# A change to a kernel

A Trainium2 kernel in raw Bass. Each change is traced through the code before it is run; then its result is given, and at the end why.

## The inputs

From the reference program:

~~~python
kernel_name = 'mk_decoder_postln_d1_seqx_r8_0e14db'
~~~

The reference program's inputs, by name, type and shape:

~~~text
x: float32 [32, 56, 128]
ctx_1024: float32 [32, 1500, 128]
L0_attn_w_attn: float32 [128, 384]
L0_attn_b_attn: float32 [384]
L0_attn_w_proj: float32 [128, 128]
L0_attn_b_proj: float32 [128]
L0_xattn_wq: float32 [128, 128]
L0_xattn_wk: float32 [128, 128]
L0_xattn_wv: float32 [128, 128]
L0_xattn_wo: float32 [128, 128]
L0_xattn_rel_bias: float32 [32, 16]
L0_ffn_w1_w: float32 [512, 128]
L0_ffn_w1_s: float32 [512]
L0_ffn_w2_w: float32 [512, 128]
L0_ffn_w2_s: float32 [512]
L0_ffn_h1_w: float32 [512, 512]
L0_ffn_h1_s: float32 [512]
L0_ffn_h2_w: float32 [512, 512]
L0_ffn_h2_s: float32 [512]
L0_ffn_w3_w: float32 [128, 512]
L0_ffn_w3_s: float32 [128]
~~~

## The kernel

This version passes the check below. Parts that the changes do not touch are left out, as marked.

~~~python
from contextlib import ExitStack
import numpy as np
import concourse.bass as bass
from concourse import mybir
F32 = mybir.dt.float32
BF16 = mybir.dt.bfloat16
ALU = mybir.AluOpType
ACT = mybir.ActivationFunctionType
AX = mybir.AxisListType
B, T, C, S = 32, 56, 128, 1500
H, DH = 16, 8
HID = 512
P = 128
EPS = 1e-5
TOK = B * T
GB = 8
NG = B // GB
GT = GB * T
TT = 2 * T
NTG = GT // TT
PAIRS = H // 2
SLOTS = 6
KRUNS = (3, 2, 1)
QPART = (0, 0, 0, 1, 1, 2)
ROWS = 2 * SLOTS * DH
C_ROW = ROWS
M_ROW = ROWS + 3
AUG = ROWS + 6
HT = H * T
HALF = HT // 2
ST = -(-S // P)
CH = 500
NCH = S // CH
RING = 3
BODY = 6
TRIPS = 4
NEAR = 146
URANGE = NEAR + T - 1
VG = 6
A_COLS, B_COLS = 3 * T, 2 * T
PIECES = 5
MASKED = -10000000000.0
LOWEST = -3.0e38
def st_rows(j):
    return min(P, S - j * P)
class Shared:
    pass
def stack_k(sp, d, m, u, signal):
    r = u % RING
    for a in range(2):
        row = a * SLOTS * DH
        for parts in KRUNS:
# ... lines 53 to 58 stand in the diff
        sb = lambda n, sh, dt=F32: ctx.enter_context(nc.sbuf_tensor(n, sh, dt))
        xt = m.xh[:, 0, :]
        qt, kt, at, qrest = (m.xh[:, i, :].rearrange("p (g n) -> p g n", g=NG) for i in (1, 2, 3, 4))
        res = m.x1[:, :, :].rearrange("p (g i) c -> p g i c", g=NG)
        wqkv, wproj, wq = sb("wqkv", [C, 3 * C]), sb("wproj", [C, C]), sb("wq", [C, C])
        bqk, bv, bproj, mask = sb("bqk", [C, 2]), sb("bv", [T, C]), sb("bproj", [TT, C]), sb("mask", [T, T])
        v = sb("v", [T, NG, GB, C])
        sc = sb("sc", [T, NG, GB, T])
        x1t = qt
        pt = at[0:T, :, :]
        smx, ssum, srec = sb("smx", [T, NG, GB]), sb("ssum", [T, NG, GB]), sb("srec", [T, NG, GB])
        stats, mv = sb("stats", [TT, NG, NTG, 6]), sb("mv", [TT, NG, NTG, 2])
        sd, rstd = sb("sd", [TT, NG, NTG]), sb("rstd", [TT, NG, NTG])
        qpart = sb("qpart", [C, 3, TOK], BF16)
        eps = sb("eps", [TT, 1])
# ... lines 74 to 80 stand in the diff
        ps = ctx.enter_context(nc.psum_tensor("sa_ps", [P, 8, 512], F32))
        s_ld, s_xn = sem("ld"), sem("xn")
        s_q, s_k, s_v, s_qe, s_ke, s_ve = (sem(n) for n in ("q", "k", "v", "qe", "ke", "ve"))
# ... lines 84 to 98 stand in the diff
            sp.dma_start(rel[:, :], d["rel_bias"]).then_inc(s_ur, 16)
            sp.dma_start(onehot[:, :], d["onehot"]).then_inc(s_ur, 16)
            sp.dma_start(wk[:, :], d["wk"]).then_inc(s_wk, 16)
            sp.dma_start(ctxt[0], d["ctxT"][0:C, :]).then_inc(s_cx[0], 16)
            for dst, src in ((wqkv, d["w_attn"]), (bqk, d["b_qk"]), (wproj, d["w_proj"]),
                             (wq, d["wq"]), (mask, d["mask"])):
                sp.dma_start(dst[:, :], src).then_inc(s_ld, 16)
            sp.dma_start(xt, d["xT"]).then_inc(s_ld, 16)
            sp.dma_start(bv[:, :], d["b_v"].broadcast_to([T, C])).then_inc(s_ld, 16)
            sp.dma_start(bproj[:, :], d["b_proj"].broadcast_to([TT, C])).then_inc(s_ld, 16)
            sp.dma_start(m.ident[:, :], d["ident"]).then_inc(s_ld, 16)
            sp.dma_start(m.x1[:, :, :], d["x"].rearrange("(i p) c -> p i c", p=TT)).then_inc(s_xn, 16)
            sp.dma_start(far[:, :], d["rel_bias"][31:32, :]).then_inc(s_far, 16)
            sp.wait_ge(s_ue, 1)
# ... lines 113 to 120 stand in the diff
                             c_parts[:, :, :]).then_inc(s_kz, 16)
            sp.wait_ge(s_ud, 16)
            skewed = d["skew"].rearrange("(p a) t u -> a p (t u)", a=2)
# ... lines 124 to 126 left out
            for n in range(RING):
# ... lines 128 to 132 left out
                sp.wait_ge(s_kw, 48 * (n + 1))
                stack_k(sp, d, m, n, s_kl)
            for g in range(NG):
# ... lines 136 to 143 stand in the diff
        def _(pool):
            nc.gpsimd.memset(m.qst[:, :, :, :], 0.0).then_inc(s_mem, 1)
            nc.gpsimd.memset(ones[:, :], 1.0).then_inc(s_mem, 1)
            nc.gpsimd.memset(eps[:, :], EPS).then_inc(s_xb, 1)
            for n in range(RING):
# ... lines 149 to 154 left out
                if n == 0:
                    pool.wait_ge(s_ld, NLD)
                    pool.wait_ge(s_xn, 16)
                    nc.gpsimd.tensor_tensor(m.x1[:, :, :], m.x1[:, :, :],
                                            bproj[:, :].unsqueeze(1).broadcast_to([TT, NG * NTG, C]),
                                            ALU.add).then_inc(s_xb, 1)
                    pool.wait_ge(s_xb, 2)
            pool.wait_ge(s_kr, 3 * RING)
            nc.gpsimd.memset(m.vals[:, :, :, :], 1.0).then_inc(s_mem, 1)
        @block.tensor
        def _(pe):
# ... lines 166 to 174 stand in the diff
                    for c in range(NCH):
                        if 3 * n + c >= 2:
# ... lines 177 to 186 stand in the diff
                        pe.wait_ge(s_nte, 2 * i)
                    for p in range(4):
                        cols = slice(p * TT, (p + 1) * TT)
                        nc.tensor.transpose(ps[:, 2, cols], m.near_nat[:, 4 * i + p, 0:P], m.ident[0:TT, 0:TT])
                        mm = nc.tensor.transpose(ps[0:NEAR - P, 3, cols], m.near_nat[:, 4 * i + p, P:NEAR],
                                                 m.ident[0:TT, 0:TT])
                    mm.then_inc(s_nt, 1)
                if st == 0:
# ... lines 195 to 198 left out
                    xg = xt[:, g * GT:(g + 1) * GT]
                    nc.tensor.matmul(ps[:, 0, 0:GT], wqkv[:, 0:C], xg, start=True, stop=True).then_inc(s_q, 1)
                    nc.tensor.matmul(ps[:, 1, 0:GT], wqkv[:, C:2 * C], xg, start=True, stop=True).then_inc(s_k, 1)
                    for b in range(GB):
                        mm = nc.tensor.matmul(ps[0:T, 2 + b // 4, (b % 4) * C:(b % 4 + 1) * C],
                                              xt[:, g * GT + b * T:g * GT + (b + 1) * T], wqkv[:, 2 * C:3 * C],
                                              start=True, stop=True)
                    mm.then_inc(s_v, 1)
                if st == 1:
# ... lines 208 to 211 left out
                    for b in range(GB):
                        mm = nc.tensor.matmul(ps[0:T, 4, b * T:(b + 1) * T], qt[:, g, b * T:(b + 1) * T],
                                              kt[:, g, b * T:(b + 1) * T], start=True, stop=True)
                    mm.then_inc(s_s, 1)
                if st == 2:
# ... lines 217 to 221 left out
                    for b in range(GB):
                        mm = nc.tensor.transpose(ps[0:T, 5, b * T:(b + 1) * T], sc[:, g, b, :], m.ident[0:T, 0:T])
                    mm.then_inc(s_pt, 1)
                if st == 3:
# ... lines 226 to 231 left out
                    for b in range(GB):
                        mm = nc.tensor.matmul(ps[:, 6, b * T:(b + 1) * T], v[:, g, b, :],
                                              pt[:, g, b * T:(b + 1) * T], start=True, stop=True)
                    mm.then_inc(s_o, 1)
                if st == 4:
                    pe.wait_ge(s_oe, g + 1)
                    if g:
                        pe.wait_ge(s_ye, g)
                    for i in range(NTG):
                        mm = nc.tensor.matmul(ps[0:TT, 7, i * C:(i + 1) * C], at[:, g, i * TT:(i + 1) * TT],
                                              wproj[:, :], start=True, stop=True)
                    mm.then_inc(s_y, 1)
                if st == 5:
# ... lines 245 to 248 left out
                    for i in range(NTG):
                        mm = nc.tensor.transpose(ps[:, 5, i * TT:(i + 1) * TT], m.x1[:, g * NTG + i, :],
                                                 m.ident[0:TT, 0:TT])
                    mm.then_inc(s_x1t, 1)
                if st == 6:
                    pe.wait_ge(s_x1e, g + 1)
                    pe.wait_ge(s_sm, NG)
                    if g:
                        pe.wait_ge(s_qr, g)
# ... lines 258 to 266 stand in the diff
                    for c in range(NCH):
                        act.wait_ge(s_kp, 3 * n + c + 1)
# ... lines 269 to 275 stand in the diff
                    nc.scalar.activation(qt[:, g, :], ps[:, 0, 0:GT], ACT.Identity, bias=bqk[:, 0:1]).then_inc(s_qe, 1)
                if st == 1:
                    act.wait_ge(s_sub, g + 1)
                    nc.scalar.activation(sc[:, g, :, :], sc[:, g, :, :], ACT.Exp).then_inc(s_e, 1)
                if st == 3:
                    act.wait_ge(s_o, g + 1)
                    nc.scalar.copy(at[:, g, :], ps[:, 6, 0:GT]).then_inc(s_oe, 1)
                if st == 4:
                    act.wait_ge(s_var, g + 1)
                    act.wait_ge(s_xb, 1)
                    nc.scalar.activation(sd[:, g, :], mv[:, g, :, 1], ACT.Sqrt, bias=eps[:, 0:1]).then_inc(s_sd, 1)
                if st == 5:
                    act.wait_ge(s_x1t, g + 1)
                    nc.scalar.copy(x1t[:, g, :], ps[:, 5, 0:GT]).then_inc(s_x1e, 1)
                if st == 6:
                    act.wait_ge(s_qx, g + 1)
                    nc.scalar.copy(qpart[:, 0, g * GT:(g + 1) * GT], ps[:, 4, 0:GT]).then_inc(s_q1, 1)
        @block.vector
        def _(dve):
            count = [0]
            def link(ins):
                count[0] += 1
                ins.then_inc(s_ch, 1)
                dve.wait_ge(s_ch, count[0])
# ... lines 300 to 307 stand in the diff
                    nc.vector.tensor_tensor(far_left[:, :], far[:, :], far_part[:, 0, :], ALU.subtract).then_inc(s_fp, 1)
                    dve.wait_ge(s_fp, 2)
                    nc.vector.tensor_copy(far_part[:, 1, :], far_left[:, :]).then_inc(s_fp, 1)
                    dve.wait_ge(s_fp, 3)
                    nc.vector.tensor_tensor(far_part[:, 2, :], far_left[:, :], far_part[:, 1, :],
                                            ALU.subtract).then_inc(s_fd, 1)
                    dve.wait_ge(s_fd, 1)
# ... lines 315 to 326 stand in the diff
                    dve.wait_ge(s_k, g + 1)
                    nc.vector.tensor_scalar(kt[:, g, :], ps[:, 1, 0:GT], bqk[:, 1:2], None, ALU.add).then_inc(s_ke, 1)
                    dve.wait_ge(s_v, g + 1)
                    nc.vector.tensor_tensor(v[:, g, :, :], ps[0:T, 2:4, :].rearrange("p a (b c) -> p (a b) c", b=4),
                                            bv[:, :].unsqueeze(1).broadcast_to([T, GB, C]), ALU.add).then_inc(s_ve, 1)
                if st == 1:
                    dve.wait_ge(s_s, g + 1)
                    nc.vector.scalar_tensor_tensor(
                        out=scg, in0=ps[0:T, 4, 0:GT].rearrange("p (b s) -> p b s", b=GB), scalar=float(C) ** -0.5,
                        in1=mask[:, :].unsqueeze(1).broadcast_to([T, GB, T]), op0=ALU.mult, op1=ALU.add).then_inc(s_sm, 1)
                    dve.wait_ge(s_sm, g + 1)
                    link(nc.vector.tensor_reduce(smx[:, g, :], scg, AX.X, ALU.max))
                    nc.vector.tensor_tensor(scg, scg, bc(smx), ALU.subtract).then_inc(s_sub, 1)
                if st == 2:
                    dve.wait_ge(s_e, g + 1)
# ... lines 342 to 347 stand in the diff
                    dve.wait_ge(s_y, g + 1)
                    dve.wait_ge(s_xb, 2)
                    nc.vector.tensor_tensor(res[:, g, :, :].rearrange("p i c -> p (i c)"), ps[0:TT, 7, :],
                                            res[:, g, :, :].rearrange("p i c -> p (i c)"),
                                            ALU.add).then_inc(s_ye, 1)
                    dve.wait_ge(s_ye, g + 1)
                    for i in range(NTG):
                        ins = nc.vector.bn_stats(stats[:, g, i, :], res[:, g, i, :])
                    link(ins)
# ... lines 357 to 362 stand in the diff
                        ins = nc.vector.tensor_scalar(m.x1[:, g * NTG + i, :], res[:, g, i, :], mv[:, g, i, 0:1],
                                                      rstd[:, g, i:i + 1], ALU.subtract, ALU.mult)
                    ins.then_inc(s_x1, 1)
                if st == 6:
                    q = lambda i: qpart[:, i, g * GT:(g + 1) * GT]
                    dve.wait_ge(s_q1, g + 1)
                    nc.vector.tensor_tensor(qrest[:, g, :], ps[:, 4, 0:GT], q(0), ALU.subtract).then_inc(s_qr, 1)
                    dve.wait_ge(s_qr, g + 1)
                    link(nc.vector.tensor_copy(q(1), qrest[:, g, :]))
                    nc.vector.tensor_tensor(q(2), qrest[:, g, :], q(1), ALU.subtract).then_inc(s_q3, 1)
def cross_attention_block(nc, d, m):
    with ExitStack() as ctx:
        sem = lambda n: ctx.enter_context(nc.semaphore("ca_" + n))
        sb = lambda n, sh, dt=F32: ctx.enter_context(nc.sbuf_tensor(n, sh, dt))
        wk, wv = sb("wk", [C, C]), sb("wv", [C, C])
        sel = sb("sel", [P, 2, P])
        ctxt = sb("ctxt", [C, RING, S])
        k_left, kpart = sb("k_left", [C, S]), sb("kpart", [C, 3, S], BF16)
        e_sb = sb("e_sb", [P, RING, HT])
        near_out = sb("near_out", [TT, 2, NEAR])
        cmax, nmax = sb("cmax", [TT, 2, 1 + NCH, PAIRS]), sb("nmax", [TT, PAIRS])
        nmp, nm_left = sb("nmp", [PAIRS, 3, TT], BF16), sb("nm_left", [PAIRS, TT])
        x_sb, den, rec = sb("x_sb", [P, PIECES * T]), sb("den", [P, PIECES * T]), sb("rec", [P, PIECES * T])
        max_ps = ctx.enter_context(nc.psum_tensor("max_ps", [P, 2, 512], F32))
        st_ps = ctx.enter_context(nc.psum_tensor("st_ps", [P, 2, 2, 512], F32))
        pv_ps = ctx.enter_context(nc.psum_tensor("pv_ps", [P, 512], F32))
        misc = ctx.enter_context(nc.psum_tensor("misc", [P, 512], F32))
        s_w = sem("w")
        s_ctx = [sem(f"ctx{r}") for r in range(RING)]
        s_kw, s_q = [sem(f"kw{i}") for i in range(3)], [sem(f"q{r}") for r in range(RING)]
        s_kl = [sem(f"kl{r}") for r in range(RING)]
        s_md = [sem(f"md{r}") for r in range(2)]
        s_mx, s_st, s_kp, s_vp, s_nt, s_pv, s_dn = (sem(n) for n in ("mx", "st", "kp", "vp", "nt", "pv", "dn"))
        s_k1, s_kf, s_k2, s_ve, s_ex, s_xr, s_nr, s_dr = (
            sem(n) for n in ("k1", "kf", "k2", "ve", "ex", "xr", "nr", "dr"))
        s_kr, s_k3, s_np = sem("kr"), sem("k3"), sem("np")
        s_mr, s_nb, s_nm, s_rc, s_xh = (sem(n) for n in ("mr", "nb", "nm", "rc", "xh"))
        block = ctx.enter_context(nc.Block())
# ... lines 401 to 412 left out
        def filled(g, n, ring, step):
            return BODY // ring * step * g + step * (n // ring + 1)
        def later(g, n):
            return not isinstance(g, int) or RING <= n < B
        def wait(eng, s, v):
            if not isinstance(v, int) or v > 0:
                eng.wait_ge(s, v)
        def live(g, n):
            return not isinstance(g, int) or 0 <= n < B
        FIRST = -2
        M0 = 6
        CHUNKS = PAIRS * NCH
# ... lines 425 to 427 left out
        def max_items(g, u, j):
            for i in range(2):
                lag, n = (1, 2 * (j + ST - M0) + i) if j < M0 else (2, 2 * (j - M0) + i)
                if live(g, u + lag):
                    yield lag, n, n // PAIRS, n % PAIRS
        def misc_user(g, u, j):
            user = MISC.get(j)
            return user if user and (later if user[0] == "k" else live)(g, u + user[2]) else None
        def misc_free(pe, g, u, j):
            for back in range(1, 4 * ST):
                uu, jj = u + (j - back) // ST, (j - back) % ST
                user = misc_user(g, uu, jj)
                if user:
                    kind, part, lag = user
                    n = batch(g, uu + lag)
                    if kind == "k":
                        pe.wait_ge(s_kf, 3 * (n - RING) + part + 1)
                    elif kind == "v":
                        pe.wait_ge(s_ve, 3 * n + part + 1)
                    else:
                        pe.wait_ge(s_dr if kind == "den" else s_nr, n + 1)
# ... lines 449 to 455 stand in the diff
                wait(pe, s_ex, batch(g, u) * ST + j - 1)
                K = st_rows(j)
                for p in range(PAIRS):
                    mm = nc.tensor.matmul(st_ps[0:K, j % 2, p // 4, (p % 4) * TT:(p % 4 + 1) * TT],
                                          m.kst[0:AUG, u % RING, p, j * P:j * P + K],
                                          m.qst[0:AUG, u % RING, p, :],
                                          start=True, stop=True)
                mm.then_inc(s_st, 1)
            def max_chunk(g, u, item):
# ... lines 465 to 472 stand in the diff
                                 m.kst[0:M_ROW, r, p, c * CH:(c + 1) * CH],
                                 start=True, stop=True).then_inc(s_mx, 1)
            def values_a(g, u, j):
                n = batch(g, u)
                wait(pe, s_ex, n * ST + j + 1)
# ... lines 478 to 480 left out
                K = st_rows(j)
                for q in range(4):
                    nc.tensor.matmul(pv_ps[32 * q:32 * q + 32, 0:A_COLS],
                                     m.vals[0:K, u % 2, j, 32 * q:32 * q + 32],
                                     e_sb[0:K, j % RING, q * A_COLS:(q + 1) * A_COLS],
                                     start=(j == 0), stop=(j == ST - 1), skip_group_check=True)
            def values_b(g, u, j):
                K = st_rows(j)
                for i in range(2):
                    q = i + 2 * (j % 2)
                    off = 4 * A_COLS + i * B_COLS
                    mm = nc.tensor.matmul(pv_ps[32 * q:32 * q + 32, A_COLS:A_COLS + B_COLS],
                                          m.vals[0:K, u % 2, j, 32 * (4 + i):32 * (5 + i)],
                                          e_sb[0:K, j % RING, off:off + B_COLS],
                                          start=False, stop=(j >= ST - 2), skip_group_check=True)
                mm.then_inc(s_pv, 1)
            def iteration(g, u):
                for j in range(ST):
                    if live(g, u):
# ... lines 500 to 503 left out
                    pv = (g, u - 1, ST - 2 + j) if j < 2 else (g, u, j - 2)
                    if live(g, pv[1]):
# ... lines 506 to 508 left out
                    if live(g, pv[1]):
                        values_b(*pv)
                    user = misc_user(g, u, j)
# ... lines 512 to 522 stand in the diff
                        for i in range(4):
                            t = 4 * part + i
                            mm = nc.tensor.matmul(misc[0:st_rows(t), i * C:(i + 1) * C],
                                                  ctxt[:, r, t * P:t * P + st_rows(t)], wv[:, :],
                                                  start=True, stop=True)
                        mm.then_inc(s_vp, 1)
                    if kind == "den":
# ... lines 530 to 533 left out
                    if kind == "nmt":
                        pe.wait_ge(s_nm, n + 1)
                        nc.tensor.transpose(misc[0:PAIRS, 0:TT], nmax[:, :], m.ident[0:TT, 0:TT]).then_inc(s_nt, 1)
            run(iteration)(pe)
        @block.vector
        def _(dve):
            def iteration(g, u):
                b = batch(g, u)
                for j in range(ST):
                    if j < 2 and live(g, u):
                        dve.wait_ge(s_st, b * ST + j + 1)
                        if j == 0:
                            t, near = st_ps[:, 0, :, 0:HALF], m.near_t0[:, :].rearrange("p (a c) -> p a c", a=2)
                        else:
                            t = st_ps[0:NEAR - P, 1, :, 0:HALF].rearrange("p a (h t) -> p a h t", t=T)
                            t = t[:, :, :, T - NEAR + P:T]
                            near = m.near_t1[:, :].rearrange("p (a h t) -> p a h t", a=2, t=T)
                            near = near[:, :, :, T - NEAR + P:T]
                        nc.vector.tensor_tensor(t, t, near, ALU.add).then_inc(s_nb, 1)
                    for lag, n, c, p in max_items(g, u, j):
                        dve.wait_ge(s_mx, (b + lag) * CHUNKS + n + 1)
                        r = (u + lag) % 2
# ... lines 556 to 563 left out
                    if j == NM and live(g, u + 1):
# ... lines 565 to 568 left out
                    if live(g, u - 1):
# ... lines 570 to 575 left out
                        if j == XH:
                            dve.wait_ge(s_rc, 2 * b)
                            nc.vector.tensor_tensor(m.xh[:, :, bass.ds((b - 1) * T, T)],
                                                    x_sb[:, :].rearrange("p (i t) -> p i t", i=PIECES),
# ... lines 580 to 583 left out
        def _(act):
# ... lines 585 to 596 left out
            def iteration(g, u):
                b = batch(g, u)
                for j in range(ST):
                    if live(g, u):
# ... lines 601 to 603 left out
                        act.wait_ge(s_st, w + 1)
                        wait(act, s_pv, w - RING + 1)
                        K = st_rows(j)
                        nc.scalar.activation(e_sb[0:K, j % RING, :].rearrange("p (a c) -> p a c", a=2),
                                             st_ps[0:K, j % 2, :, 0:HALF], ACT.Exp).then_inc(s_ex, 1)
                    if j == 1 and live(g, u - 1):
                        act.wait_ge(s_pv, b * ST)
                        wait(act, s_xh, b - 1)
                        nc.scalar.copy(x_sb[:, :], pv_ps[:, 0:PIECES * T]).then_inc(s_xr, 1)
                    user = misc_user(g, u, j)
                    if user:
                        kind, part, lag = user
                        n = batch(g, u + lag)
                        if kind == "k":
                            act.wait_ge(s_kp, 3 * (n - RING) + part + 1)
                            if part == 0:
                                wait(act, s_kw[0], 16 * (n - RING))
                                wait(act, s_k3, n - RING)
                            cols = slice(part * CH, (part + 1) * CH)
                            nc.scalar.copy(kpart[:, 0, cols], misc[:, 0:CH]).then_inc(s_k1, 1)
                            nc.scalar.copy(k_left[:, cols], misc[:, 0:CH]).then_inc(s_kf, 1)
                        if kind == "v":
                            v_copy(n, u + lag, part)
                        if kind == "den":
                            act.wait_ge(s_dn, n + 1)
                            nc.scalar.copy(den[:, :], misc[:, 0:PIECES * T]).then_inc(s_dr, 1)
                        if kind == "nmt":
                            act.wait_ge(s_nt, n + 1)
                            if live(g, u):
                                act.wait_ge(s_md[u % 2], filled(g, u, 2, 48))
                            nc.scalar.copy(nmp[:, 0, :], misc[0:PAIRS, 0:TT])
                            nc.scalar.copy(nm_left[:, :], misc[0:PAIRS, 0:TT]).then_inc(s_nr, 1)
# ... lines 636 to 641 left out
        def _(pool):
            def iteration(g, u):
# ... lines 644 to 648 left out
                if live(g, u + 1):
# ... lines 650 to 667 left out
                    pool.wait_ge(s_k3, b + 1)
            run(iteration)(pool)
        @block.sync
# ... lines 671 to 690 stand in the diff
                if later(g, u + 3):
                    sp.wait_ge(s_k1, 3 * (b + 1))
                    store_k(u + 3, 0)
                if live(g, u + 4):
                    if live(g, u + 1):
# ... lines 696 to 700 left out
                if live(g, u + 1):
                    sp.wait_ge(s_np, 3 * (b + 2))
                    for i in range(3):
                        sp.dma_start(m.qst[M_ROW + i:M_ROW + i + 1, (u + 1) % RING, :, :],
# ... lines 705 to 708 left out
            for dst, src in ((wk, d["wk"]), (wv, d["wv"])):
                sp.dma_start(dst[:, :], src).then_inc(s_w, 16)
            for i in range(2):
# ... lines 712 to 717 stand in the diff
    KC = HID // P
# ... lines 719 to 725 stand in the diff
        res, x2 = sb("f_res", [TT, NG, NTG, C]), sb("x2", [TT, NG, NTG, C])
        stats, mv = sb("f_stats", [TT, NG, NTG, 6]), sb("f_mv", [TT, NG, NTG, 2])
        sd, rstd, eps = sb("f_sd", [TT, NG, NTG]), sb("f_rstd", [TT, NG, NTG]), sb("f_eps", [TT, 1])
        x2t = sb("x2t", [C, NG, GT])
        gate, ha, hb = sb("gate", [P, 2, GT]), sb("ha", [P, KC, NG, GT]), sb("hb", [P, KC, NG, GT])
        y3, out = sb("y3", [TT, 2, NTG, C]), sb("out_sb", [TT, NG, NTG, C])
        ps = ctx.enter_context(nc.psum_tensor("ff_ps", [P, 8, 512], F32))
        s_ld, s_y, s_ye, s_var, s_sd, s_x2, s_t, s_te = (sem(n) for n in ("ld", "y", "ye", "var", "sd", "x2", "t", "te"))
# ... lines 734 to 740 stand in the diff
        items += [("h2", g, o, 0) for g in range(NG) for o in range(KC)]
# ... lines 742 to 755 stand in the diff
                sp.dma_start(dst[:, :, :], d[src].rearrange("(k p) n -> p k n", p=P)).then_inc(s_ld, 16)
            for i in range(4):
                sp.dma_start(scales[:, i, :], d["scales"][i]).then_inc(s_ld, 16)
            sp.dma_start(s3[:, :], d["s3"].broadcast_to([TT, C])).then_inc(s_ld, 16)
            for g in range(NG):
                sp.wait_ge(s_o, g + 1)
                sp.dma_start(d["out"][g * GT:(g + 1) * GT, :].rearrange("(i p) c -> p i c", p=TT),
                             out[:, g, :, :]).then_inc(s_out, 16)
            sp.wait_ge(s_out, 16 * NG)
        @block.gpsimd
        def _(pool):
# ... lines 767 to 780 stand in the diff
                pe.wait_ge(s_x2, g + 1)
                if g:
                    pe.wait_ge(s_te, g)
                for i in range(NTG):
                    mm = nc.tensor.transpose(ps[:, 1, i * TT:(i + 1) * TT], x2[:, g, i, :], m.ident[0:TT, 0:TT])
                mm.then_inc(s_t, 1)
            def product(n):
                kind, g, o, w = items[n]
                free(pe, n)
                if kind == "in":
                    pe.wait_ge(s_te, g + 1)
                    mm = nc.tensor.matmul(ps[:, bank(n), 0:GT], (w1, w2)[w][:, o * P:(o + 1) * P], x2t[:, g, :],
                                          start=True, stop=True)
                else:
                    weights, src, s = (h1, ha, s_u) if kind == "h1" else (h2, hb, s_h1)
                    pe.wait_ge(s, (g + 1) * KC)
                    for k in range(KC):
# ... lines 798 to 813 stand in the diff
                pe.wait_ge(s_h2, (g + 1) * KC)
                if g >= 2:
                    pe.wait_ge(s_y3e, g - 1)
                for i in range(NTG):
                    for k in range(KC):
                        mm = nc.tensor.matmul(ps[0:TT, g % 2, i * C:(i + 1) * C], ha[:, k, g, i * TT:(i + 1) * TT],
                                              w3[:, k, :], start=(k == 0), stop=(k == KC - 1))
# ... lines 821 to 827 stand in the diff
                nc.scalar.activation(sd[:, g, :], mv[:, g, :, 1], ACT.Sqrt, bias=eps[:, 0:1]).then_inc(s_sd, 1)
            def transposed(g):
                act.wait_ge(s_t, g + 1)
# ... lines 831 to 839 stand in the diff
                    if g * KC + o >= 2:
# ... lines 841 to 848 stand in the diff
                        n = number[kind, g, o, 0]
                        act.wait_ge(s_mm, n + 1)
                        nc.scalar.activation(dst[:, o, g, :], ps[:, bank(n), 0:GT], ACT.Gelu,
                                             scale=scales[:, row, o:o + 1]).then_inc(s, 1)
            for g in range(NG):
                deviation(g, NG)
        @block.vector
        def _(dve):
            count = [0]
            def link(ins):
                count[0] += 1
                ins.then_inc(s_ch, 1)
                dve.wait_ge(s_ch, count[0])
            def norm(g, dst, done, last=0):
                for i in range(NTG):
                    ins = nc.vector.bn_stats(stats[:, g, i, :], res[:, g, i, :])
# ... lines 865 to 870 left out
                for i in range(NTG):
                    ins = nc.vector.tensor_scalar(dst[:, g, i, :], res[:, g, i, :], mv[:, g, i, 0:1],
                                                  rstd[:, g, i:i + 1], ALU.subtract, ALU.mult)
# ... lines 874 to 889 stand in the diff
                    dve.wait_ge(s_g, g * KC + o + 1)
                    nc.vector.scalar_tensor_tensor(out=ha[:, o, g, :], in0=ps[:, bank(n), 0:GT],
                                                   scalar=scales[:, 1, o:o + 1], in1=gate[:, o % 2, :],
                                                   op0=ALU.mult, op1=ALU.mult).then_inc(s_u, 1)
            for g in range(NG):
                dve.wait_ge(s_y3, g + 1)
                nc.vector.tensor_tensor(y3[:, g % 2, :, :], ps[0:TT, g % 2, :].rearrange("p (i c) -> p i c", i=NTG),
                                        s3[:, :].unsqueeze(1).broadcast_to([TT, NTG, C]), ALU.mult).then_inc(s_y3e, 1)
                dve.wait_ge(s_y3e, g + 1)
                link(nc.vector.tensor_tensor(res[:, g, :, :], y3[:, g % 2, :, :], x2[:, g, :, :], ALU.add))
                norm(g, out, s_o, NG)
def build(nc, d):
# ... lines 902 to 907 stand in the diff
        with ExitStack() as inner:
            ib = lambda n, sh, dt=F32: inner.enter_context(nc.sbuf_tensor(n, sh, dt))
            m.near_nat = ib("near_nat", [TT, PAIRS, NEAR])
            m.near_t0, m.near_t1 = ib("near_t0", [P, HT]), ib("near_t1", [NEAR - P, HT])
            m.kst, m.qst = ib("kst", [P, RING, PAIRS, S], BF16), ib("qst", [P, RING, PAIRS, TT], BF16)
            m.vals = ib("vals", [P, 2, ST, 32 * VG])
# ... lines 914 to 926 left out
def _selectors():
    out = np.zeros((2, P, P), np.float32)
# ... lines 929 to 933 left out
def _by_pair(w):
    return np.asarray(w).reshape(C, PAIRS, 2, DH).transpose(0, 2, 3, 1).reshape(C, C)
def _wo_pieces(wo):
    out = np.zeros((P, PIECES, C), wo.dtype)
    rows = wo.reshape(H, DH, C)
# ... lines 939 to 944 left out
def kernel(x, ctx_1024, L0_attn_w_attn, L0_attn_b_attn, L0_attn_w_proj, L0_attn_b_proj, L0_xattn_wq, L0_xattn_wk,
# ... lines 946 to 949 left out
    x, ctx = np.asarray(x), np.asarray(ctx_1024)
    flat = x.reshape(TOK, C)
    b_attn = np.asarray(L0_attn_b_attn)
    arrays = {
        "x": flat, "xT": flat.T, "ctxT": ctx.transpose(0, 2, 1).reshape(B * C, S),
        "w_attn": L0_attn_w_attn, "b_qk": b_attn[0:2 * C].reshape(2, C).T, "b_v": b_attn[2 * C:].reshape(1, C),
        "w_proj": L0_attn_w_proj, "b_proj": np.asarray(L0_attn_b_proj).reshape(1, C),
        "mask": np.where(np.tril(np.ones((T, T), bool)), 0.0, MASKED).astype(np.float32),
        "wq": _by_pair(L0_xattn_wq), "wk": _by_pair(L0_xattn_wk), "wv": L0_xattn_wv, "wo": _wo_pieces(np.asarray(L0_xattn_wo)),
        "rel_bias": L0_xattn_rel_bias, "onehot": _onehot(), "ident": np.eye(P, dtype=np.float32),
# ... lines 960 to 962 left out
        "scales": np.stack([np.asarray(a).reshape(HID // P, P).T
# ... lines 964 to 974 left out
    d["qslots"] = nc.dram_tensor("qslots", (2, SLOTS, C // 2, TOK), BF16, kind="Internal").ap()
# ... lines 976 to 979 left out
~~~

## The check

Each version is built for the chip and then run in the instruction-level simulator with its race detector on. The run must end, and the outputs must be finite and agree with the reference within bounds. A version can fail by a data race, a semaphore race, a deadlock, NaN or inf, wrong values, a read of memory that it has not written, or a refusal by the build. The simulator fills memory that was never written with NaN and refuses most reads of bytes that still belong to an earlier tile. The race detector takes semaphore waits and drains, with what follows from them, as order. Queue order serves between TensorE's matmuls and transposes, except in the row-tile case below; on another engine it does not order a compute instruction's write after an earlier compute instruction's read, whatever the distance. It also counts as data races, when nothing orders them, two engines on one PSUM bank and 32-partition quadrant, reads included; two matmuls from different row tiles of one tiling mode into one bank and quadrant; and two Pool instructions in which different Q7 cores both read or both write the same 16 partitions, the cores being counted from each operand's start partition. A wait on an engine's compute instruction covers its earlier compute instructions. Most reads of SBUF or PSUM bytes last written under another tensor's name are refused, padding included.

## Change 1, to the kernel above

~~~diff
--- before.py
+++ after.py
@@ -53,6 +53,11 @@
             sp.dma_start(m.kst[row:row + parts * DH, r, :, :],
                          d["kparts"][r, a, 0:parts, :, :].rearrange("i (e p) s -> (i e) p s", e=DH)).then_inc(signal, 16)
             row += parts * DH
+def stack_q(sp, d, m, n, u, signal):
+    for a in range(2):
+        sp.dma_start(m.qst[a * SLOTS * DH:(a + 1) * SLOTS * DH, u % RING, :, a * T:(a + 1) * T],
+                     d["qslots"][a, :, :, bass.ds(n * T, T)].rearrange(
+                         "i (e p) t -> (i e) p t", e=DH)).then_inc(signal, 16)
 def self_attention_block(nc, d, m):
     with ExitStack() as ctx:
         sem = lambda n: ctx.enter_context(nc.semaphore("sa_" + n))
@@ -74,7 +79,7 @@
         rel, onehot, u_sb = sb("rel", [32, H]), sb("onehot", [32, URANGE]), sb("u_sb", [H, URANGE])
         far, far_left = sb("far", [1, H]), sb("far_left", [1, H])
         far_part, c_parts = sb("far_part", [1, 3, H], BF16), sb("c_parts", [1, 3, HT], BF16)
-        ones = sb("ones", [AUG - ROWS, S], BF16)
+        ones = sb("ones", [AUG - ROWS, S // 2], BF16)
         flat = m.vals[:, :, :, :].rearrange("p a b c -> p (a b c)")
         ctxt, k_left = [flat[:, i * S:(i + 1) * S] for i in range(2)], flat[:, 2 * S:3 * S]
         wk, kpart = sb("wk0", [C, C]), sb("kpart0", [C, 3, S], BF16)
@@ -84,15 +89,21 @@
         s_s, s_sm, s_sub, s_e, s_p = (sem(n) for n in ("s", "sm", "sub", "e", "p"))
         s_pt, s_pte, s_o, s_oe, s_y, s_ye = (sem(n) for n in ("pt", "pte", "o", "oe", "y", "ye"))
         s_var, s_sd, s_x1, s_x1t, s_x1e = (sem(n) for n in ("var", "sd", "x1", "x1t", "x1e"))
-        s_qx, s_q1, s_qr, s_q3, s_out, s_ch, s_xb = (sem(n) for n in ("qx", "q1", "qr", "q3", "out", "ch", "xb"))
+        s_qx, s_q1, s_qr, s_q3, s_ql, s_ch, s_xb = (sem(n) for n in ("qx", "q1", "qr", "q3", "ql", "ch", "xb"))
         s_ur, s_u, s_ue, s_ud, s_un, s_nt, s_nte = (sem(n) for n in ("ur", "u", "ue", "ud", "un", "nt", "nte"))
         s_far, s_fp, s_fd, s_kz, s_mem, s_id = (sem(n) for n in ("far", "fp", "fd", "kz", "mem", "id"))
         s_cx = [sem(f"cx{n}") for n in range(RING)]
         s_wk, s_kp, s_kf, s_kr, s_kw, s_kl = (sem(n) for n in ("wk", "kp", "kf", "kr", "kw", "kl"))
         block = ctx.enter_context(nc.Block())
-        K_AT, K_BANK = {(0, 0): 0, (2, 0): 1, (3, 2): 2}, (6, 6, 2)
-        NEAR_AT = {(3, 3): 0, (3, 4): 1}
-        tau_stages = [(tau - st, st) for tau in range(NG + 6) for st in range(7) if 0 <= tau - st < NG]
+        K_AT, K_BANK = {0: 0, 3: 1, 5: 2}, (6, 6, 2)
+        NEAR_AT = {6: 0, 7: 1}
+        def schedule(stages):
+            number = {"pt": 2, "x1": 4}
+            for tau in range(NG + 6):
+                yield tau, "start"
+                for st in stages:
+                    if 0 <= tau - number.get(st, st) < NG:
+                        yield tau - number.get(st, st), st
         NLD = 16 * 9
         @block.sync
         def _(sp):
@@ -113,8 +124,8 @@
             sp.dma_start(d["skew"], u_sb[:, :].unsqueeze(1).broadcast_to([H, T, URANGE])).then_inc(s_ud, 16)
             sp.dma_start(ctxt[1], d["ctxT"][C:2 * C, :]).then_inc(s_cx[1], 16)
             sp.wait_ge(s_mem, 2)
-            sp.dma_start(m.kst[ROWS:AUG, :, :, :].rearrange("k r p s -> k (r p) s"),
-                         ones[:, :].unsqueeze(1).broadcast_to([AUG - ROWS, RING * PAIRS, S])).then_inc(s_kz, 16)
+            sp.dma_start(m.kst[ROWS:AUG, :, :, :].rearrange("k r p (a s) -> k (r p a) s", a=2),
+                         ones[:, :].unsqueeze(1).broadcast_to([AUG - ROWS, 2 * RING * PAIRS, S // 2])).then_inc(s_kz, 16)
             sp.wait_ge(s_fd, 4)
             for r in range(RING):
                 sp.dma_start(m.qst[C_ROW:C_ROW + 3, r, :, :].rearrange("i p c -> i (p c)"),
@@ -136,8 +147,12 @@
                 sp.wait_ge(s_q3, g + 1)
                 for slot, i in enumerate(QPART):
                     sp.dma_start(d["qslots"][:, slot, :, g * GT:(g + 1) * GT],
-                                 qpart[:, i, g * GT:(g + 1) * GT]).then_inc(s_out, 16)
-            sp.wait_ge(s_out, 16 * SLOTS * NG)
+                                 qpart[:, i, g * GT:(g + 1) * GT]).then_inc(m.s_qd[g], 16)
+                if g == 0:
+                    sp.wait_ge(m.s_qd[0], 16 * SLOTS)
+                    for n in range(RING):
+                        stack_q(sp, d, m, n, n, s_ql)
+            sp.wait_ge(s_ql, 32 * RING)
             sp.wait_ge(s_kz, 16 * (1 + RING))
             sp.wait_ge(s_kl, 96 * RING)
         @block.gpsimd
@@ -166,9 +181,9 @@
             pe.wait_ge(s_ur, 32)
             nc.tensor.matmul(ps[0:H, 5, 0:URANGE], rel[:, :], onehot[:, :], start=True, stop=True).then_inc(s_u, 1)
             pe.wait_ge(s_wk, 16)
-            for g, st in tau_stages:
-                if (g, st) in K_AT:
-                    n = K_AT[g, st]
+            for g, st in schedule((2, 4, 5, 6, 0, 1, 3)):
+                if st == "start" and g in K_AT:
+                    n = K_AT[g]
                     pe.wait_ge(s_cx[n], 16)
                     if K_BANK[n] == 2:
                         pe.wait_ge(s_ve, NG)
@@ -177,10 +192,10 @@
                             pe.wait_ge(s_kf, 3 * n + c - 1)
                         nc.tensor.matmul(ps[:, K_BANK[n] + c % 2, 0:CH], wk[:, :], ctxt[n % 2][:, c * CH:(c + 1) * CH],
                                          start=True, stop=True).then_inc(s_kp, 1)
-                if (g, st) == (0, 0):
+                if (g, st) == (0, "start"):
                     pe.wait_ge(s_ld, NLD)
-                if (g, st) in NEAR_AT:
-                    i = NEAR_AT[g, st]
+                if st == "start" and g in NEAR_AT:
+                    i = NEAR_AT[g]
                     pe.wait_ge(s_un, 32)
                     pe.wait_ge(s_kf, 3 * RING)
                     if i:
@@ -258,9 +273,9 @@
                     nc.tensor.matmul(ps[:, 4, 0:GT], wq[:, :], x1t[:, g, :], start=True, stop=True).then_inc(s_qx, 1)
         @block.scalar
         def _(act):
-            for g, st in tau_stages:
-                if (g, st) in K_AT:
-                    n = K_AT[g, st]
+            for g, st in schedule((5, 6, 4, 0, 3, 1)):
+                if st == "start" and g in K_AT:
+                    n = K_AT[g]
                     if n:
                         act.wait_ge(s_kw, 48 * n)
                         act.wait_ge(s_kr, 3 * n)
@@ -269,7 +284,7 @@
                         cols, src = slice(c * CH, (c + 1) * CH), ps[:, K_BANK[n] + c % 2, 0:CH]
                         nc.scalar.copy(kpart[:, 0, cols], src)
                         nc.scalar.copy(k_left[:, cols], src).then_inc(s_kf, 1)
-                if (g, st) == (0, 0):
+                if (g, st) == (0, "start"):
                     act.wait_ge(s_ld, NLD)
                 if st == 0:
                     act.wait_ge(s_q, g + 1)
@@ -300,8 +315,8 @@
             dve.wait_ge(s_u, 1)
             nc.vector.tensor_copy(u_sb[:, :], ps[0:H, 5, 0:URANGE]).then_inc(s_ue, 1)
             dve.wait_ge(s_ld, NLD)
-            for g, st in tau_stages:
-                if (g, st) == (0, 1):
+            for g, st in schedule((2, 4, 6, 0, 1, "pt", "x1")):
+                if (g, st) == (1, "start"):
                     dve.wait_ge(s_far, 16)
                     nc.vector.tensor_copy(far_part[:, 0, :], far[:, :]).then_inc(s_fp, 1)
                     dve.wait_ge(s_fp, 1)
@@ -315,12 +330,14 @@
                     for i in range(3):
                         nc.vector.tensor_copy(c_parts[:, i, :].rearrange("o (h t) -> o h t", h=H),
                                               far_part[:, i, :].unsqueeze(2).broadcast_to([1, H, T])).then_inc(s_fd, 1)
-                if (g, st) in NEAR_AT:
-                    i = NEAR_AT[g, st]
+                if st == "start" and g in NEAR_AT:
+                    i = NEAR_AT[g]
                     cols = slice(i * 4 * TT, (i + 1) * 4 * TT)
                     dve.wait_ge(s_nt, i + 1)
                     nc.vector.tensor_copy(m.near_t0[:, cols], ps[:, 2, 0:4 * TT]).then_inc(s_nte, 1)
                     nc.vector.tensor_copy(m.near_t1[:, cols], ps[0:NEAR - P, 3, 0:4 * TT]).then_inc(s_nte, 1)
+                if st == "start":
+                    continue
                 scg = sc[:, g, :, :]
                 bc = lambda a: a[:, g, :].unsqueeze(2).broadcast_to([T, GB, T])
                 if st == 0:
@@ -342,6 +359,7 @@
                     link(nc.vector.tensor_reduce(ssum[:, g, :], scg, AX.X, ALU.add))
                     link(nc.vector.reciprocal(srec[:, g, :], ssum[:, g, :]))
                     nc.vector.tensor_tensor(scg, scg, bc(srec), ALU.mult).then_inc(s_p, 1)
+                if st == "pt":
                     dve.wait_ge(s_pt, g + 1)
                     nc.vector.tensor_copy(pt[:, g, :], ps[0:T, 5, 0:GT]).then_inc(s_pte, 1)
                 if st == 4:
@@ -357,6 +375,7 @@
                     for i in range(NTG):
                         ins = nc.vector.bn_aggr(mv[:, g, i, :], stats[:, g, i, :])
                     ins.then_inc(s_var, 1)
+                if st == "x1":
                     dve.wait_ge(s_sd, g + 1)
                     link(nc.vector.reciprocal(rstd[:, g, :], sd[:, g, :]))
                     for i in range(NTG):
@@ -449,7 +468,6 @@
                     return
         @block.tensor
         def _(pe):
-            pe.wait_ge(s_w, 16 * 4)
             def scores(g, u, j):
                 if j == 0:
                     pe.wait_ge(s_md[u % 2], filled(g, u, 2, 48))
@@ -465,8 +483,8 @@
                 lag, n, c, p = item
                 r = (u + lag) % RING
                 if n == 0:
-                    pe.wait_ge(s_q[r], filled(g, u + lag, RING, 32))
                     if later(g, u + lag):
+                        pe.wait_ge(s_q[r], filled(g, u + lag - RING, RING, 32))
                         pe.wait_ge(s_kl[r], filled(g, u + lag - RING, RING, 96))
                 wait(pe, s_mr, batch(g, u + lag) * CHUNKS + n - 1)
                 nc.tensor.matmul(max_ps[0:TT, n % 2, 0:CH], m.qst[0:M_ROW, r, p, :],
@@ -512,11 +530,13 @@
                     if not user:
                         continue
                     kind, part, lag = user
+                    if isinstance(g, int) and u == -1:
+                        pe.wait_ge(s_w, 16 * 4)
                     misc_free(pe, g, u, j)
                     n, r = batch(g, u + lag), (u + lag) % RING
+                    if kind in "kv" and part == 0:
+                        pe.wait_ge(s_ctx[r], filled(g, u + lag, RING, 16))
                     if kind == "k":
-                        if part == 0:
-                            pe.wait_ge(s_ctx[r], filled(g, u + lag, RING, 16))
                         nc.tensor.matmul(misc[:, 0:CH], wk[:, :], ctxt[:, r, part * CH:(part + 1) * CH],
                                          start=True, stop=True).then_inc(s_kp, 1)
                     if kind == "v":
@@ -671,20 +691,13 @@
         def _(sp):
             def load_ctx(n, u):
                 sp.dma_start(ctxt[:, u % RING, :], d["ctxT"][bass.ds(n * C, C), :]).then_inc(s_ctx[u % RING], 16)
-            def load_q(n, u):
-                for a in range(2):
-                    sp.dma_start(m.qst[a * SLOTS * DH:(a + 1) * SLOTS * DH, u % RING, :, a * T:(a + 1) * T],
-                                 d["qslots"][a, :, :, bass.ds(n * T, T)].rearrange(
-                                     "i (e p) t -> (i e) p t", e=DH)).then_inc(s_q[u % RING], 16)
             def store_k(u, i):
                 sp.dma_start(d["kparts"][u % RING, :, i, :, :], kpart[:, i, :]).then_inc(s_kw[i], 16)
             def iteration(g, u):
                 b = batch(g, u)
-                if live(g, u + 2):
-                    if live(g, u - 1):
-                        sp.wait_ge(s_st, b * ST)
-                    load_q(b + 2, u + 2)
                 if later(g, u + 2):
+                    sp.wait_ge(s_st, b * ST)
+                    stack_q(sp, d, m, b + 2, u + 2, s_q[(u + 2) % RING])
                     for i in range(3):
                         sp.wait_ge(s_kw[i], 16 * b)
                     stack_k(sp, d, m, u + 2, s_kl[(u + 2) % RING])
@@ -712,6 +725,9 @@
                 sp.dma_start(sel[:, i, :], d["sel"][i]).then_inc(s_w, 16)
             for n in range(2):
                 load_ctx(n, n)
+            for g in range(NG):
+                sp.wait_ge(m.s_qd[g], 16 * SLOTS)
+            sp.dma_start(m.wo[:, :, :], d["wo"]).then_inc(m.s_wo, 16)
             run(iteration)(sp)
             sp.wait_ge(s_xh, B)
 def ffn_block(nc, d, m):
@@ -719,7 +735,6 @@
     with ExitStack() as ctx:
         sem = lambda n: ctx.enter_context(nc.semaphore("ff_" + n))
         sb = lambda n, sh, dt=F32: ctx.enter_context(nc.sbuf_tensor(n, sh, dt))
-        wo = sb("wo", [P, PIECES, C])
         w1, w2, w3 = sb("w1", [C, HID]), sb("w2", [C, HID]), sb("w3", [P, KC, C])
         h1, h2 = sb("h1", [P, KC, HID]), sb("h2", [P, KC, HID])
         scales, s3 = sb("scales", [P, 4, KC]), sb("s3", [TT, C])
@@ -734,7 +749,7 @@
         s_mm, s_g, s_u, s_h1, s_h2, s_y3, s_y3e = (sem(n) for n in ("mm", "g", "u", "h1", "h2", "y3", "y3e"))
         s_out, s_o, s_ch, s_eps = (sem(n) for n in ("out", "o", "ch", "eps"))
         block = ctx.enter_context(nc.Block())
-        NLD = 16 * 11
+        NLD = 16 * 10
         BANKS = 6
         items = [("in", g, o, w) for g in range(NG) for o in range(KC) for w in range(2)]
         items += [("h1", g, o, 0) for g in range(NG) for o in range(KC)]
@@ -742,14 +757,16 @@
         number = {it: n for n, it in enumerate(items)}
         def bank(n):
             return 2 + n % BANKS
+        Y_BANK = (0, 7, 6, 5)
         def free(pe, n):
+            if n < BANKS and bank(n) in Y_BANK:
+                pe.wait_ge(s_ye, Y_BANK.index(bank(n)) + 1)
             if n >= BANKS:
                 kind, g, o, w = items[n - BANKS]
                 s = {("in", 0): s_g, ("in", 1): s_u, ("h1", 0): s_h1, ("h2", 0): s_h2}[kind, w]
                 pe.wait_ge(s, g * KC + o + 1)
         @block.sync
         def _(sp):
-            sp.dma_start(wo[:, :, :], d["wo"]).then_inc(s_ld, 16)
             for dst, src in ((w1, "w1"), (w2, "w2")):
                 sp.dma_start(dst[:, :], d[src]).then_inc(s_ld, 16)
             for dst, src in ((w3, "w3"), (h1, "h1"), (h2, "h2")):
@@ -767,14 +784,11 @@
             nc.gpsimd.memset(eps[:, :], EPS).then_inc(s_eps, 1)
         @block.tensor
         def _(pe):
-            pe.wait_ge(s_ld, NLD)
             def project(g):
-                if g:
-                    pe.wait_ge(s_ye, g)
                 for i in range(NTG):
                     t0 = g * GT + i * TT
                     for k in range(PIECES):
-                        mm = nc.tensor.matmul(ps[0:TT, 0, i * C:(i + 1) * C], m.xh[:, k, t0:t0 + TT], wo[:, k, :],
+                        mm = nc.tensor.matmul(ps[0:TT, Y_BANK[g], i * C:(i + 1) * C], m.xh[:, k, t0:t0 + TT], m.wo[:, k, :],
                                               start=(k == 0), stop=(k == PIECES - 1))
                 mm.then_inc(s_y, 1)
             def transposes(g):
@@ -798,16 +812,16 @@
                         mm = nc.tensor.matmul(ps[:, bank(n), 0:GT], weights[:, k, o * P:(o + 1) * P], src[:, k, g, :],
                                               start=(k == 0), stop=(k == KC - 1))
                 mm.then_inc(s_mm, 1)
-            project(0)
-            project(1)
+            pe.wait_ge(m.s_wo, 16)
+            for g in range(NG):
+                project(g)
             transposes(0)
+            pe.wait_ge(s_ld, NLD)
             for g in range(NG):
                 for n in range(2 * KC * g, 2 * KC * (g + 1)):
                     product(n)
-                    if n == 2 * KC * g + 3 and g + 2 < NG:
-                        project(g + 2)
-                if g + 1 < NG:
-                    transposes(g + 1)
+                    if n == 2 * KC * g + KC and g + 1 < NG:
+                        transposes(g + 1)
             for n in range(2 * KC * NG, len(items)):
                 product(n)
             for g in range(NG):
@@ -821,7 +835,6 @@
                 mm.then_inc(s_y3, 1)
         @block.scalar
         def _(act):
-            act.wait_ge(s_ld, NLD)
             act.wait_ge(s_eps, 1)
             def deviation(g, last=0):
                 act.wait_ge(s_var, last + g + 1)
@@ -831,9 +844,10 @@
                 nc.scalar.copy(x2t[:, g, :], ps[:, 1, 0:GT]).then_inc(s_te, 1)
             deviation(0)
             transposed(0)
-            for g in range(NG):
-                if g + 1 < NG:
-                    deviation(g + 1)
+            for g in range(1, NG):
+                deviation(g)
+            act.wait_ge(s_ld, NLD)
+            for g in range(NG):
                 for o in range(KC):
                     n = number["in", g, o, 0]
                     act.wait_ge(s_mm, n + 1)
@@ -841,8 +855,8 @@
                         act.wait_ge(s_u, g * KC + o - 1)
                     nc.scalar.activation(gate[:, o % 2, :], ps[:, bank(n), 0:GT], ACT.Silu,
                                          scale=scales[:, 0, o:o + 1]).then_inc(s_g, 1)
-                if g + 1 < NG:
-                    transposed(g + 1)
+                    if o == KC // 2 and g + 1 < NG:
+                        transposed(g + 1)
             for kind, row, dst, s in (("h1", 2, hb, s_h1), ("h2", 3, ha, s_h2)):
                 for g in range(NG):
                     for o in range(KC):
@@ -874,16 +888,15 @@
                 ins.then_inc(done, 1)
             def first(g):
                 dve.wait_ge(s_y, g + 1)
-                nc.vector.tensor_tensor(res[:, g, :, :].rearrange("p i c -> p (i c)"), ps[0:TT, 0, :],
+                nc.vector.tensor_tensor(res[:, g, :, :].rearrange("p i c -> p (i c)"), ps[0:TT, Y_BANK[g], :],
                                         m.x1[:, g * NTG:(g + 1) * NTG, :].rearrange("p i c -> p (i c)"),
                                         ALU.add).then_inc(s_ye, 1)
                 dve.wait_ge(s_ye, g + 1)
                 norm(g, x2, s_x2)
+            for g in range(NG):
+                first(g)
             dve.wait_ge(s_ld, NLD)
-            first(0)
-            for g in range(NG):
-                if g + 1 < NG:
-                    first(g + 1)
+            for g in range(NG):
                 for o in range(KC):
                     n = number["in", g, o, 1]
                     dve.wait_ge(s_mm, n + 1)
@@ -902,6 +915,9 @@
     with ExitStack() as ctx:
         sb = lambda n, sh, dt=F32: ctx.enter_context(nc.sbuf_tensor(n, sh, dt))
         m = Shared()
+        m.s_qd = [ctx.enter_context(nc.semaphore(f"qd{g}")) for g in range(NG)]
+        m.s_wo = ctx.enter_context(nc.semaphore("wo_ready"))
+        m.wo = sb("wo_sb", [P, PIECES, C])
         m.ident = sb("ident_sb", [P, P])
         m.x1 = sb("x1", [TT, NG * NTG, C])
         m.xh = sb("xh", [P, PIECES, TOK])
~~~

### Trace

1. The hunks, in order.
- `stack_q`: new helper, DMAs `qslots` into `qst` rows 0-95.
- `ones`: halved to `S // 2`; the `kst[ROWS:AUG]` fill is re-viewed.
- `s_out` becomes `s_ql` in the list of semaphores; `K_AT` and `NEAR_AT` are re-keyed by tau, and `tau_stages` becomes `schedule`, with stage orders per engine.
- Sync, self-attention: `m.s_qd[g]`, `stack_q` for n=0..2, end waits.
- Tensor, scalar, vector loops: "start" events; "pt" and "x1" split off on the vector engine.
- Cross-attention: `s_w` wait moved, `s_q` wait now for later batches only, `s_ctx` wait also for "v", `load_q` removed, `s_qd` waits and the `wo` load added.
- FFN: `m.wo`, `NLD` 160, `Y_BANK`, all projections first, loops reordered.
- `build`: five outer semaphores, `m.wo`.

2. `stack_q` shapes. The target is [48, 8, 56]; the source (6, 64, 56) becomes "(i e) p t" = (48, 8, 56). Rows 0-47 and 48-95 do not meet the C rows from 96. The memset of `qst` precedes by `sp.wait_ge(s_mem, 2)`. Batches 0-2 use tokens 0-167, inside group 0 (448), after `s_qd[0]` reaches 6*16 = 96. `s_ql` ends at 3*2*16 = 96 = `32 * RING`. Closed.

3. `ones` fill. Strides 12000, 1500, 750 merge to 48 runs of 750, equal to `2 * RING * PAIRS`. Legal, same bytes covered.

4. Space: is the self-attention phase still inside about 212,800 bytes? Outer: 2560+512+8192+35840 = 47104. Inner: 4672+3584+3584+72000+5376+18432 = 107648. Local up to `mask` 3816, `v` 16384, `sc` 7168, statistics 384+384+128+128, `qpart` 10752: 39144; then 4+64+804+804+64+64+96+5376+1500+512+9000 = 18288, giving 57432. Total 212184; padding to 32 bytes adds 136, to 64 adds 296. It fits by a few hundred bytes. The halved `ones` pays for part of `m.wo`; the printed allocations fit.

5. `schedule`, cycles. Tensor order per tau: 2,4,5,6,0,1,3; scalar 5,6,4,0,3,1; vector 2,4,6,0,1,pt,x1. At tau 5: vector 2 (g=3) needs `s_e` from tau 4; tensor 4 (g=1) needs `s_oe` 2 from tau 4; vector 4 needs `s_y` 2; scalar 4 needs `s_var`; x1 needs `s_sd`. Tensor 5 (g=0) shares bank 5 with the g=3 transposes, read by "pt" in the same tau; its wait lines are left out. Could a wait for `s_pte` 4 there cycle through vector stage 6? At tau 5 vector 6 has g=-1 and does not run, so "pt" is reachable. At tau 6 `s_pte` is already 4. At tau 8, tensor 6 (g=2) needs `s_x1e` 3 from tau 7 and `s_qr` 2 from tau 7. No cycle. "start" with g=9 is harmless: vector continues before indexing `sc`, the other engines match no stage.

6. K chunks. n=0 at tau 0, n=1 at tau 3 on banks 6,7, n=2 at tau 5 on banks 2,3 after `s_ve` 4. Chunk index 3 (bank 6) waits only `s_kf` 2, while chunk 2 also used bank 6. Is that open? Tensor stage 1, g=0, at tau 1 needs the scalar result `qt`, produced after the K0 copies in scalar order, so its completion covers chunk 2. Index 4 waits 3, index 5 waits 4, which covers chunk 3. Bank 6 then goes to stage 3, g=0, at tau 3; its six wait lines are left out, unchanged, and no printed line shows a missing wait. Bank 7 goes to stage 4 after `s_oe` 1, which follows the K1 copies on the scalar engine. Near transposes at tau 6 wait `s_kf` 9. The scalar engine's `s_kw` 48 at tau 3 needs sync past `s_fd` 4, set at vector tau 1.

7. The x1 split. `mv` written, `s_var`, scalar `s_sd`, then vector reads `mv`: the own-engine read after write is closed by that chain. `link` still increments and waits in program order.

8. `s_qd` no longer drained in self-attention for g=1..3. Can cross-attention overwrite `qpart` while those DMAs read? With the allocations laid in order, `qpart` sits at local 28392-39144. Cross: `wk`, `wv`, `sel` to 2048, `ctxt` to 20048, `k_left` to 26048, `kpart` to 35048, `e_sb` to 45800. So `kpart` and `e_sb` overlap; the early DMAs (`wk`, `ctxt`) do not. `kpart` first takes batch 3: scalar waits `s_kp`, tensor waits `s_ctx[0]` 32, whose second load is issued in `iteration`, after sync waited all four `s_qd`. `e_sb` is written after `s_st`, and scores wait `s_md[0]` 48, also DMAs of `iteration`. `near_out`, `cmax` start at 45800. Closed by these chains.

9. `s_q` counts. Later batch n=3: `filled(g, 0, 3, 32)` = 32, one `stack_q` of 2*16; n=6: 64. The same shift as `s_kl`, whose issue condition `later(g, u + 2)` it now shares. For u≥1, slot (u+2)%3 held batch u-1, and `s_st` at b*ST means its scores, and max chunks before them, are over. Batches 0-2 rest on `s_ql` at the end of self-attention. The later batches' reads of `qslots` follow all `s_qd`.

10. `s_w` moved to misc users at u=-1. Which user can run at u=-2? "k" needs n≥3; `store_k(u + 3, 0)` shows lag 3, giving n=1. Sync's check of `live(g, u + 1)` before reloading slot u+4 fits lag 1 for "v", giving n=-1; "den" and "nmt" are not live either. `MISC` itself is left out. At u=-1 "v" for batch 0 meets the wait, and also `s_ctx[0]` 16. The load of n+3 follows the use of n, so one increment only meets the wait.

11. FFN banks. Projections fill 0, 7, 6, 5. Product n=3 (bank 5) waits `s_ye` 4, n=4 (bank 6) 3, n=5 (bank 7) 2; n=0..2 use 2..4. y3 on banks 0 and 1 comes after `s_h2`, past `s_ye` 4 and every `s_te`. `m.wo` is written in the outer tensor and read after `s_wo` 16. Loads: 2+3+4+1 = 10, matching `NLD`.

12. FFN order. Scalar: deviation 0, transposed 0, deviations 1-3; vector: first 0..3. first(1) needs `s_sd` 2, after transposed(0), which needs `s_x2` 1 only. At g=0, transposes(1) follows product 4, the one scalar o=2 waits for; then transposed(1) lets product 8 proceed. The last group skips it. `scales` and `s3` are read after `s_ld` on both engines. Closed.

13. Weighing. The riskiest new access is the undrained `qpart` read across the phase change, closed by the `s_ctx` and `s_md` chains behind sync's `s_qd` waits; the narrow space total follows. Left-out wait lines of stages 3 and 5 are the remaining doubt. The forecast is a pass.

Verdict before the run: it passes the check (chance of passing: 80 in 100).

### Result

The version passed the check.

## Why change 1 passed

A near version failed with a data race:

~~~text
RaceCondition: Single-core race (core 0)
READ(ctxt) without proper synchronization with prior op WRITE(ctxt) that updates ca_ctx0 to 16, but this READ only waited on ca_ctx0 >= 0. The prior op is SDMA packets on HWDGE queue of SP (qSPDynamicHW) engines 0,1,2,3,4,5,6,7,8,9,10,11,12,13,14,15 (#85 on engine 0).
Prior Instruction I-8064 :  SP DMACopy out=[dt.float32@ctxt_set:[[4500, 128], [1, 1500]]] in=[dt.float32@in_ctxT_set:[[1500, 128], [1, 1500]]] queue=qSPDynamicHW mode=Copy oob_is_err=True cce_op=AluOpType.bypass single_packet=False ant_dge_precooked=True  update:S[ca_ctx0]+=16
[cut]
~~~

From that version to this one:

~~~diff
--- before.py
+++ after.py
@@ -535,7 +535,7 @@
                     misc_free(pe, g, u, j)
                     n, r = batch(g, u + lag), (u + lag) % RING
+                    if kind in "kv" and part == 0:
+                        pe.wait_ge(s_ctx[r], filled(g, u + lag, RING, 16))
                     if kind == "k":
-                        if part == 0:
-                            pe.wait_ge(s_ctx[r], filled(g, u + lag, RING, 16))
                         nc.tensor.matmul(misc[:, 0:CH], wk[:, :], ctxt[:, r, part * CH:(part + 1) * CH],
                                          start=True, stop=True).then_inc(s_kp, 1)
~~~

It holds because the "v" products, and not only the "k" products, now wait for their context load: `if kind in "kv" and part == 0:` before `pe.wait_ge(s_ctx[r], filled(g, u + lag, RING, 16))`. The first wait, for batch 0, is `s_ctx[0]` at 16.

Batches 0 to 2 get no "k" product in this block, since `misc_user` asks `later`, so the old wait under "k" never ran for them. The kernel before the change likely protected batch 0 through `s_q`. At u = -2, j = 6, `max_chunk` waited `s_q[r]` at 32, posted by `load_q` DMAs that SP issued after `load_ctx`. By the Trainium skill's page on DMA, a semaphore increment lands only after every earlier write from the same SDMA engine. The change moves those loads to `stack_q` in self-attention and restricts the `s_q` wait to later batches, so that cover is gone (its role is read from the code, not run).

The near version kept the wait under "k". Its message names the write that takes `ca_ctx0` to 16 and a read that "only waited on ca_ctx0 >= 0". The part shown does not name the reader; by the lines that differ, which add a wait only ahead of "v", it is the `ctxt[:, r, t * P:...]` matmul of "v". The two versions differ only in where that wait stands. The deciding rule, from the message, is that the write of a DMA on SP's queue must be ordered before its bytes are read, by a wait on its semaphore or by another wait that covers it.

The trace in hindsight. The forecast was right. 

Step 10 decided it: "v" for batch 0 meets `s_ctx[0]` 16, the wait whose removal the near run fails on. It did not say what covered that read before, likely the `s_q` wait that batches 0 to 2 no longer make.

The recounts hold: 212184 bytes in step 4, 39144 in step 8, 96 for `s_qd[0]` and `s_ql` in step 2, ten loads in step 11.

Step 5 (the stage 5 waits), step 6 (stages 1 and 3), step 8 (the `s_md` loads) and step 10 (`MISC`, the reload lines) rested on left-out lines. For the simulator the pass settles those doubts and the narrow space sum; the chip was not run.

To carry over. When a change moves DMA loads elsewhere or drops a wait on them, check every reader of other buffers loaded earlier on that queue: the removed wait may have been the only order those readers had.
